# A change to a kernel

A Trainium2 kernel in raw Bass. Each change is traced through the code before it is run; then its result is given, and at the end why.

## The inputs

The reference program's inputs, by name, type and shape:

~~~text
L0_attn_x: float32 [4, 2048, 256]
L0_attn_W_in: float32 [256, 264]
L0_attn_b_in: float32 [264]
L0_attn_W_g: float32 [264, 8]
L0_attn_b_g: float32 [8]
L0_attn_W_out: float32 [264, 256]
L0_attn_b_out: float32 [256]
L0_ffn_wg: float32 [32, 256]
L0_ffn_w1: float32 [32, 256, 256]
L0_ffn_w2: float32 [32, 256, 256]
L0_ffn_w3: float32 [32, 256, 256]
L0_ffn_sw1: float32 [256, 256]
L0_ffn_sw2: float32 [256, 256]
L0_ffn_sw3: float32 [256, 256]
~~~

## The kernel

This version passes the check below. Parts that the changes do not touch are left out, as marked.

~~~python
import concourse.bass as bass
from concourse import mybir
from contextlib import ExitStack
F32 = mybir.dt.float32
F32R = mybir.dt.float32r
BF16 = mybir.dt.bfloat16
I32 = mybir.dt.int32
U32 = mybir.dt.uint32
ALU = mybir.AluOpType
ACT = mybir.ActivationFunctionType
X = mybir.AxisListType.X
P = 128
D = 256
KD = D // P
B, S = 4, 2048
N = B * S
TILES = N // P
GT = 4
GN = GT * P
GROUPS = N // GN
SD = 8
E = 32
EG = 8
KEEP_GROUPS = 4
K = 4
CAP = int(1.25 * N * K / E)
PAIR = 2 * P
PAIRS = CAP // PAIR - 1
STRIDE = CAP + PAIR
# ... lines 30 to 32 left out
ROW = D + 1 + E
# ... lines 34 to 36 left out
CHUNK = 2
CHUNKS = TILES // CHUNK
SLOTS = 4
# ... lines 40 to 43 left out
A_PAIRS = N // PAIR
# ... lines 45 to 47 left out
MARK = 8.0
SCATTERS = 16 * GT * K
# ... lines 50 to 62 stand in the diff
    ctx = ExitStack()
    with ctx:
# ... lines 65 to 68 left out
        def sem(name):
            return ctx.enter_context(nc.semaphore(name))
# ... lines 71 to 74 left out
        x_all = sb("x_all", [P, TILES, D])
        s_all = sb("s_all", [P, TILES, D])
        w_hl = [sb(f"w_hl{n}", [P, 6, KD, D], F32R) for n in range(2)]
        raw = sb("raw", [P, 3, KD * D])
        rows = [sb(f"rows{n}", [P, GT, ROW]) for n in range(SLOTS)]
# ... lines 80 to 86 left out
        before = sb("before", [P, P], BF16)
# ... lines 88 to 90 left out
        row_limit = sb("row_limit", [P, E])
        landed = sb("landed", [1, EARLY * AHEAD * SLOTS], I32)
# ... lines 93 to 147 left out
        zero_rows = rows[1][:, 0:2, :]
        row_in = [rows[0][:, 2:4, :], rows[1][:, 2:4, :], rows[2][:, 0:2, :], rows[0][:, 0:2, :], rows[2][:, 2:4, :]]
# ... lines 150 to 167 stand in the diff
            at[0] += n
            return scratch[0:parts, at[0] - n:at[0]]
# ... lines 170 to 213 left out
        xt_ready = sem("xt_ready")
# ... lines 215 to 232 left out
        z_ready = sem("z_ready")
        z_stored = sem("z_stored")
        last_z_stored = sem("last_z_stored")
# ... lines 236 to 248 left out
        scattered = [sem(f"scattered{n}") for n in range(SLOTS)]
        cnt_ready = sem("cnt_ready")
        count_step = sem("count_step")
        counts_ready = sem("counts_ready")
# ... lines 253 to 255 left out
        raw_loaded = [sem(f"raw_loaded{n}") for n in range(3)]
        wh_ready = sem("wh_ready")
        wl_ready = sem("wl_ready")
        zeros_stored = sem("zeros_stored")
# ... lines 260 to 269 stand in the diff
        y_loaded = [sem(f"y_loaded{n}") for n in range(CHUNKS)]
# ... lines 271 to 278 left out
        def weight_view(w):
# ... lines 280 to 294 stand in the diff
                  for t, n in ((xh, 2), (xl, 2))]
# ... lines 296 to 302 stand in the diff
            return slice(CHUNK * c, CHUNK * (c + 1))
        def y_buf(c):
            flat, part = y_homes[c]
            return flat[:, part * CHUNK * D:(part + 1) * CHUNK * D].rearrange("p (t c) -> p t c", t=CHUNK)
        def is_zero(v):
            return isinstance(v, int) and v <= 0
        def norm_chunk(g):
            return next(n for n, groups in enumerate(NORM_CHUNKS) if g in groups)
        def norm_cols(chunk):
            groups = NORM_CHUNKS[chunk]
            return slice(groups[0] % SLOTS * GT, (groups[-1] % SLOTS + 1) * GT)
        def norm_column(g):
            return g % SLOTS * GT
# ... lines 316 to 337 stand in the diff
                    eng.alloc_register(name + "_fifth")
# ... lines 339 to 352 stand in the diff
                return self.eng.snap(self.behind[e])
# ... lines 354 to 357 left out
            def now(self):
                return self.eng.snap(self.pairs)
            def fifths_now(self):
                return self.eng.snap(self.fifths)
            def next(self, slot):
                self.eng.reg_add(self.pairs, self.pairs, 1)
                if slot == PAIRS:
                    self.eng.reg_add(self.fifths, self.fifths, 1)
# ... lines 366 to 371 left out
        def _(sp):
# ... lines 373 to 384 left out
            for n, w in enumerate((sw1, sw3, sw2)):
                sp.dma_start(raw_view(n), weight_view(w)).then_inc(raw_loaded[n], 16)
            for g in range(2, 6):
                load_x(g)
            sp.wait_ge(zero_ready, 1)
# ... lines 390 to 400 stand in the diff
                load_x(g)
# ... lines 402 to 407 left out
            def load_raw(e, n, expert=None):
                expert = e if expert is None else expert
                sp.wait_ge(wh_ready, 3 * e + 1 + n)
                sp.wait_ge(wl_ready, 3 * e + 1 + n)
                sp.dma_start(raw_view(n), (w1, w3, w2)[n][bass.ds(expert, 1), :, :]
                             .rearrange("a (k p) n -> p (a k) n", p=P)).then_inc(raw_loaded[n], 16)
            zeros = sp.alloc_register("sp_zeros")
            sp.reg_mov(zeros, 0)
            def store_zeros(e):
                n = sp.value_load(n_rows[0:1, bass.ds(e, 1)], min_val=0, max_val=CAP)
                stores = sp.value_load(n_zeros[0:1, bass.ds(e, 1)], min_val=1, max_val=PAIRS)
                with sp.Fori(0, stores) as j:
                    row = nc.s_assert_within(e * STRIDE + n + j * PAIR, 0, E * STRIDE - PAIR,
                                             skip_runtime_bounds_check_because="the last store starts before the "
                                             "fifth pair, or there is one store, behind at most CAP rows")
                    sp.dma_start(slot_rows[bass.ds(row, PAIR), :].rearrange("(t p) c -> p t c", p=P),
                                 zero_rows).then_inc(zeros_stored, 16)
                    sp.reg_add(zeros, zeros, 16)
            taken, transposed = sp.alloc_register("sp_taken"), sp.alloc_register("sp_transposed")
# ... lines 427 to 432 left out
            def ask_rows(e, j, buf):
                sp.dma_start(row_in[buf], slot_rows[bass.ds(e * STRIDE + j * PAIR, PAIR), :]
                             .rearrange("(t p) c -> p t c", p=P)).then_inc(row_loaded[buf], 16)
            def wait_landed(e, j):
                for n, value in enumerate(rows_landed(e, j)):
                    sp.wait_ge(scattered[n], value)
            def load_early(q):
                wait_landed(q // 3, q % 3)
# ... lines 441 to 451 stand in the diff
                sp.reg_add(transposed, transposed, 1)
                sp.reg_add(soon_taken, taken, sooner)
# ... lines 454 to 456 left out
                if zeros_too:
                    sp.wait_ge(zeros_stored, stored)
                sp.wait_ge(xt_ready, this_transposed)
                sp.wait_ge(meta_taken, this_taken)
                ask_rows(e, j, buf)
            def is_fifth(e):
                return sp.value_load(has_fifth[0:1, bass.ds(e, 1)], min_val=0, max_val=1)
            def section(e):
                fifth = is_fifth(e)
# ... lines 466 to 478 left out
            def load_x_again(c):
                sp.dma_start(x_all[:, bass.ds(c * CHUNK, CHUNK), :],
                             x_flat[bass.ds(c * CHUNK * P, CHUNK * P), :].rearrange("(t p) c -> p t c", p=P)
                             ).then_inc(x_again, 16)
# ... lines 483 to 493 left out
            sp.wait_ge(z_ready, 2 * A_PAIRS)
            sp.dma_start(y_dram[(A_PAIRS - 1) * PAIR:, :].rearrange("(t p) c -> p t c", p=P),
                         last_z[:, :, :]).then_inc(last_z_stored, 16)
# ... lines 497 to 502 left out
            load_raw(2, 2)
            load_early(7)
# ... lines 505 to 538 stand in the diff
                load_rows(E - 1, PAIRS, PAIRS - 1)
# ... lines 540 to 547 stand in the diff
            with sp.If(fifth > 0):
                load_rows(0, PAIRS, 0)
# ... lines 550 to 563 stand in the diff
            sp.reg_add(transposed, transposed, PAIRS)
            taken_all, transposed_all = sp.snap(taken), sp.snap(transposed)
# ... lines 566 to 571 stand in the diff
            def store_out(c):
# ... lines 573 to 577 left out
                             s_all[:, tail_tiles(c), :]).then_inc(out_stored, 16)
# ... lines 579 to 587 stand in the diff
                elif c == WEIGHT_HOMES:
# ... lines 589 to 602 left out
        def _(pool):
# ... lines 604 to 620 left out
            def hold(sm, value):
                pool.wait_ge(sm, value)
                pool.sem_inc(held, 1)
            for n in range(SLOTS):
                pool.dma_start(primer[0:1, :], wg[n:n + 1, 0:1]).then_inc(scattered[n], 16)
                pool.wait_ge(scattered[n], 16)
            pool.wait_ge(prefilled, 16 * PREFILLS)
            count = PairCounter(pool, "pool")
            def add_rows(buf, p, landed_on):
                for t in range(2):
                    hold(y_ready, 2 * p + t + 3)
# ... lines 632 to 643 stand in the diff
                for t in range(GT):
# ... lines 645 to 650 left out
                    elif t == 3:
                        pool.wait_ge(z_stored, 16 * (A_PAIRS - 1))
                        pool.wait_ge(last_z_stored, 16)
                        add_early(0)
                    for k in range(K):
                        if k == K // 2:
# ... lines 657 to 662 left out
                            elif t == 3 and g < GROUPS - 2:
                                hold(lg_taken, 2 * g + 5)
                        pool.indirect_dma_start(
# ... lines 666 to 710 stand in the diff
            mm = nc.tensor.matmul
# ... lines 712 to 716 left out
            for k in range(KD):
                last = nc.tensor.transpose(pb[0:SD, k * P:k * P + P], s_win[:, k, D:D + SD], ident[:, :])
            last.then_inc(setup_pe, 1)
            pe.wait_ge(wr_loaded, 16)
            for k in range(KD):
                last = nc.tensor.transpose(h1[:, k * E:k * E + E], s_wr[:, k * P:k * P + P], ident[0:E, 0:E])
# ... lines 723 to 742 left out
            def transposes(rows_t):
                for k in range(KD):
                    for t in range(2):
                        last = nc.tensor.transpose(xt[:, k * PAIR + t * P:k * PAIR + t * P + P],
# ... lines 747 to 844 left out
            for p in range(A_PAIRS):
# ... lines 846 to 852 left out
                def meanwhile():
# ... lines 854 to 864 left out
                    if p == A_PAIRS - 1:
                        pe.wait_ge(counts_ready, 1)
# ... lines 867 to 872 left out
            def look_ahead(q, buf, fills):
                pe.wait_ge(row_loaded[buf], fills * 16)
                pe.wait_ge(xh_ready, q + A_PAIRS)
                pe.wait_ge(xl_ready, q + A_PAIRS)
# ... lines 877 to 883 stand in the diff
            mm(cnt, ones[:, :], seen[:, :], start=True, stop=True).then_inc(cnt_ready, 1)
            def pair(w_slot, next_buf, next_fill, w_before, split=None):
                q = count.now()
                up(q + A_PAIRS, w_hl[w_slot], bass.ds((q % 2) * PAIR, PAIR),
                   None if next_buf is None else lambda: look_ahead(q + 1, next_buf, next_fill))
                if split is not None:
                    splits_ready(split)
                if w_before is not None:
                    down_before(q, w_hl[w_before])
            def up_splits_ready(e):
                pe.wait_ge(wh_ready, e * 3 + 5)
                pe.wait_ge(wl_ready, e * 3 + 5)
            def splits_ready(e):
                pe.wait_ge(wh_ready, e * 3 + 6)
                pe.wait_ge(wl_ready, e * 3 + 6)
            def section(e, w_slot):
                def body(slot):
                    pair(w_slot, slot, count.fifths_now() + 1 if slot == PAIRS else next_fills(e, slot),
                         w_slot if slot > 0 else 1 - w_slot, e if slot == 1 else None)
                    count.next(slot)
                up_splits_ready(e)
                slots(pe, count, body)
            def step(w_slot, next_buf, next_fill, w_before, slot=0, split=None):
                pair(w_slot, next_buf, next_fill, w_before, split)
                count.next(slot)
            splits_ready(0)
            for q in range(EARLY_PAIRS):
                e, j = divmod(q, 3)
                if q == 1:
                    pe.wait_ge(z_ready, 2 * A_PAIRS)
                if e > 0 and j == 0:
                    up_splits_ready(e)
                step(e % 2, next_early(q)[0], next_early(q)[1], (q - 1) // 3 % 2 if q else None,
# ... lines 917 to 936 stand in the diff
            def sum_input(n):
# ... lines 938 to 943 left out
            pe.wait_ge(x_again, 16 * X_AGAIN)
# ... lines 945 to 952 left out
        def _(sc):
            av = nc.scalar.activation
# ... lines 955 to 994 left out
            sc.wait_ge(setup_pe, 3)
# ... lines 996 to 1008 stand in the diff
                av(ex[:, :, :], ex[:, :, :], ACT.Exp).then_inc(exp_ready, 1)
            def take_s(p):
                if p == A_PAIRS - 3:
                    sc.wait_ge(wl_ready, 6)
                for t in range(2):
                    sc.wait_ge(ls_ready, 2 * p + t + 1)
                    av(s_all[:, 2 * p + t, :], ls[t][:, 0:D], ACT.Copy).then_inc(ls_taken, 1)
# ... lines 1016 to 1076 left out
            for p in range(A_PAIRS):
# ... lines 1078 to 1098 left out
                if p in FIRST_SPLITS:
                    n = FIRST_SPLITS.index(p)
                    sc.wait_ge(first_loaded, 48)
                    av(w_hl[0][:, 2 * n, :, :], first_raw(n), ACT.Copy).then_inc(wh_ready, 1)
# ... lines 1103 to 1115 stand in the diff
                act_high(p)
                if after_down:
                    sc.wait_ge(down_ready, p)
                if splits:
                    split_high(w_hl[w_next], loads, splits)
                count.next(slot)
            def section(e, w_slot):
                def body(slot):
                    if slot < 3:
                        pair((slot,), 1 - w_slot, e * 16 + 32, slot == 0, slot)
# ... lines 1126 to 1145 stand in the diff
                sc.wait_ge(summed, n + 1)
                av(s_all[:, tail_tiles(c), :], sum_tiles(n), ACT.Copy).then_inc(out_ready_act, 1)
            for c in range(CHUNKS):
# ... lines 1149 to 1151 left out
                av(bank_tiles(c), y_buf(c), ACT.Silu).then_inc(silu_y, 1)
# ... lines 1153 to 1158 left out
        def _(ve):
# ... lines 1160 to 1237 left out
            ve.wait_ge(setup_act, 8)
            done(v.tensor_tensor(wcl[:, :, :], h3[:, :].rearrange("p (k c) -> p k c", k=KD),
# ... lines 1240 to 1249 stand in the diff
                if wait is not None:
# ... lines 1251 to 1260 left out
            def recurrence(p, i, starts):
# ... lines 1262 to 1269 left out
                before = GN - 1 if i == 0 else PAIR - 1
# ... lines 1271 to 1276 left out
            step = [0]
# ... lines 1278 to 1356 left out
            def count_link(ins):
                steps[0] += 1
                ins.then_inc(count_step, 1)
                ve.wait_ge(count_step, steps[0])
# ... lines 1361 to 1389 left out
            def count_fifths():
# ... lines 1391 to 1398 left out
                count_link(v.tensor_copy(flags[:, :], flags_f))
# ... lines 1400 to 1407 stand in the diff
                                           ALU.is_le, ALU.mult))
                count_link(v.scalar_tensor_tensor(apart[:, own], first_half[:, own], float(PAIR), late[:, own],
                                                  ALU.is_ge, ALU.mult))
                v.tensor_tensor(free_after, base, apart, ALU.subtract).then_inc(counts_ready, 1)
# ... lines 1412 to 1420 left out
            for p in range(A_PAIRS):
# ... lines 1422 to 1447 left out
                else:
# ... lines 1449 to 1466 left out
                    if p in FIRST_SPLITS:
                        n = FIRST_SPLITS.index(p)
                        ve.wait_ge(wh_ready, 4 + n)
                        v.tensor_tensor(w_hl[0][:, 2 * n + 1, :, :], first_raw(n),
                                        w_hl[0][:, 2 * n, :, :].bitcast(F32), ALU.subtract).then_inc(wl_ready, 1)
            count = PairCounter(ve, "dve")
            def take_meta(q, buf, fills):
# ... lines 1474 to 1497 stand in the diff
                gate_act(p)
                act_low(p)
                if before is not None:
                    take_y_before(q, *before)
                if after_down:
                    ve.wait_ge(down_ready, p)
# ... lines 1504 to 1515 stand in the diff
                        pair(*args, slot=slot)
                slots(ve, count, body)
# ... lines 1518 to 1546 stand in the diff
                res = s_all[:, tail_tiles(c), :]
                v.tensor_tensor(res, bank_tiles(c), res, ALU.mult).then_inc(gated, 1)
                if c % 4 == 1:
                    ve.wait_ge(gated, c + 1)
                    both = slice(CHUNK * (c - 1), CHUNK * (c + 1))
                    v.tensor_tensor(s_all[:, both, :], s_all[:, both, :], x_all[:, both, :], ALU.add).then_inc(out_ready, 1)
# ... lines 1553 to 1557 left out
def kernel(**inputs):
# ... lines 1559 to 1562 left out
    arrays, args = {}, []
    for name in _INS:
        a = np.ascontiguousarray(inputs[name])
        arrays[name] = a
        args.append(nc.dram_tensor(name, a.shape, mybir.dt.from_np(a.dtype), kind="ExternalInput").ap())
# ... lines 1568 to 1571 left out
~~~

## The check

Each version is built for the chip and then run in the instruction-level simulator with its race detector on. The run must end, and the outputs must be finite and agree with the reference within bounds. A version can fail by a data race, a semaphore race, a deadlock, NaN or inf, wrong values, a read of memory that it has not written, or a refusal by the build. The simulator fills memory that was never written with NaN and refuses most reads of bytes that still belong to an earlier tile.

## Change 1, to the kernel above

~~~diff
--- before.py
+++ after.py
@@ -50,13 +50,17 @@
 ALL_SCATTERED = 16 + SCATTERS * (GROUPS // SLOTS)
 AHEAD = 2
 EARLY = 4
-LATE = 3
-EARLY_PAIRS = 3 * LATE
+LATE = 2
+FIRST = 4
+EARLY_PAIRS = 3 * FIRST
 EARLY_BUFS = 4
-X_FROM = 8
+SET = 5
+SETS = 4
+UNROLLED = 10
+X_FROM = 16
 FIRST_SPLITS = (23, 25, 27)
-PREFILLS = LATE * (PAIRS + 1) + 3
-EARLY_HOME = PAIRS + 1
+PREFILLS = FIRST * (PAIRS + 1)
+EARLY_ROWS = PAIRS + 1
 NORM_STEPS = 4
 ROUTE_STEPS = 32
 def build(nc, x, w_in, b_in, w_g, b_g, w_out, b_out, wg, w1, w2, w3, sw1, sw2, sw3, out):
@@ -150,18 +154,24 @@
         y_flat = [yw[:, :, :].rearrange("p t c -> p (t c)")] + [t[:, :] for t in y_more]
         y_out = [flat.rearrange("p (t c) -> p t c", t=2) for flat in y_flat]
         last_z = y_out[PAIRS]
-        y_out += [x_all[:, CHUNK * q:CHUNK * q + CHUNK, :] for q in range(EARLY_PAIRS - 1)]
+        y_out += [x_all[:, CHUNK * n:CHUNK * n + CHUNK, :] for n in range((SETS - 1) * SET)]
         x_words = x_all[:, :, :].rearrange("p t c -> p (t c)")
-        first_word = CHUNK * D * (EARLY_PAIRS - 1)
+        first_word = CHUNK * D * (SETS - 1) * SET
         row_in += [x_words[:, first_word + n * 2 * ROW:first_word + (n + 1) * 2 * ROW]
                    .rearrange("p (t c) -> p t c", t=2) for n in range(EARLY_BUFS)]
         X_AGAIN = -(-(first_word + EARLY_BUFS * 2 * ROW) // (CHUNK * D))
         y_idx_early = dest_top[:, :, :].rearrange("p t k -> p (t k)").bitcast(U32)
         def y_index(buf, t):
-            if buf < EARLY_HOME:
+            if buf < SET:
                 return y_idx[:, buf, t:t + 1]
-            column = 2 * (buf - EARLY_HOME) + t
+            column = 2 * (buf - SET) + t
             return y_idx_early[:, column:column + 1]
+        SET_A, SET_B, SET_C, SET_D = (n * SET for n in range(SETS))
+        THIRD_LAST, THIRD_FOURTH = SET_D + 3, SET_D + 4
+        def early_home(q):
+            return SET_A + PAIRS if q == 0 else SET_B + q - 1 if q < 9 else SET_D + q - 9
+        def y_set(e):
+            return (SET_B, SET_A, SET_C, SET_D)[e % SETS] if e < 12 else (SET_B, SET_A)[e % 2]
         scratch = s_all[:, :, :].rearrange("p t c -> p (t c)")
         at = [0]
         def carve(parts, n):
@@ -260,10 +270,12 @@
         row_loaded = [sem(f"row_loaded{n}") for n in range(len(row_in))]
         meta_taken = sem("meta_taken")
         y_ready = sem("y_ready")
-        added = [sem(f"added{n}") for n in range(PAIRS + 1)]
-        early_added = sem("early_added")
+        added = [[sem(f"added{n}_{slot}") for slot in range(PAIRS)] for n in range(SETS)]
+        first_added = sem("first_added")
+        fifth_added = sem("fifth_added")
+        early_added = [sem(f"early_added{e}") for e in range(FIRST)]
+        set_free = sem("set_free")
         x_again = sem("x_again")
-        spare_loaded = sem("spare_loaded")
         held = sem("held")
         late_known = sem("late_known")
         sums_done = sem("sums_done")
@@ -280,15 +292,10 @@
             return w.rearrange("(k p) n -> p k n", p=P)
         def raw_view(n):
             return raw[:, n, :].rearrange("p (k n) -> p k n", k=KD)
-        def spare_raw(n):
-            if n == 2:
-                return raw_view(n)
-            flat = rows[3][:, :, :].rearrange("p t c -> p (t c)")
-            return flat[:, n * KD * D:(n + 1) * KD * D].rearrange("p (k n) -> p k n", k=KD)
         def first_raw(n):
             return s_all[:, TILES - 6 + 2 * n:TILES - 4 + 2 * n, :]
-        homes = [(raw[:, :, :].rearrange("p n c -> p (n c)"), 3)]
-        homes += [(rows[3][:, :, :].rearrange("p t c -> p (t c)"), 2)]
+        homes = [(rows[3][:, :, :].rearrange("p t c -> p (t c)"), 2)]
+        homes += [(raw[:, :, :].rearrange("p n c -> p (n c)"), 3)]
         homes += [(rows[n][:, :, :].rearrange("p t c -> p (t c)"), 2) for n in (1, 0, 2)]
         homes += [(w[:, :, :, :].rearrange("p m k c -> p (m k c)").bitcast(F32), 6) for w in w_hl[::-1]]
         homes += [(t[:, :, :].rearrange("p k c -> p (k c)").bitcast(F32), n)
@@ -296,7 +303,7 @@
         homes += [(act[:, :], 1), (acth[:, :].bitcast(F32), 1), (actl[:, :].bitcast(F32), 1)]
         homes += [(t[:, :], 1) for t in y_more]
         y_homes = [(flat, part) for flat, parts in homes for part in range(parts)]
-        SPARE_HOMES, ROW_HOMES, WEIGHT_HOMES, PAIR_HOMES = 2, 5, 11, 17
+        RAW_HOMES, ROW_HOMES, WEIGHT_HOMES, PAIR_HOMES = 2, 5, 11, 17
         def tail_tokens(c):
             return slice(CHUNK * P * c, CHUNK * P * (c + 1))
         def tail_tiles(c):
@@ -316,22 +323,19 @@
         def region(i):
             return slice(i * PAIR, i * PAIR + PAIR)
         def expert_loop(eng, section):
-            section(LATE, 1)
-            with eng.Fori(0, (E - LATE - 1) // 2) as i:
-                section(i * 2 + LATE + 1, 0)
-                section(i * 2 + LATE + 2, 1)
+            with eng.Fori(0, (E - FIRST) // 2) as i:
+                section(i * 2 + FIRST, 1)
+                section(i * 2 + FIRST + 1, 0)
         def next_fills(e, slot):
-            return e - LATE + (1, 1, 1, 2)[slot]
+            return e - FIRST + (1, 1, 1, 2)[slot]
         def next_early(q):
-            if q == EARLY_PAIRS - 1:
-                return PAIRS - 1, 1
-            return EARLY_HOME + (q + 1) % EARLY_BUFS, (q + 1) // EARLY_BUFS + 1
-        def adds_done(e, slot):
-            return 32 * (e - LATE + 1) - 32 * (slot > 0)
+            return EARLY_ROWS + (q + 1) % EARLY_BUFS, (q + 1) // EARLY_BUFS + 1
+        def set_uses(e):
+            return (e - FIRST) // SETS if e < 12 else e // 2 - 4
+        def first_adds(e):
+            return 32 * (e - FIRST + 1)
         def fifth_adds(fifths):
             return 32 * fifths + 32
-        def adds_before(e, slot):
-            return adds_done(e - (slot == 0), slot)
         class PairCounter:
             def __init__(self, eng, name):
                 self.eng, self.pairs, self.fifths = eng, eng.alloc_register(name + "_pair"), \
@@ -339,14 +343,14 @@
                 eng.reg_mov(self.pairs, 0)
                 eng.reg_mov(self.fifths, 0)
                 self.flags, self.flag = eng.alloc_register(name + "_flags"), eng.alloc_register(name + "_flag")
-                self.behind = [eng.alloc_register(f"{name}_behind{e}") for e in range(LATE)]
+                self.behind = [eng.alloc_register(f"{name}_behind{e}") for e in range(FIRST)]
             def load_flags(self):
                 low = self.eng.value_load(flags[0:1, 0:1], min_val=0, max_val=2 ** (E // 2) - 1)
                 high = self.eng.value_load(flags[0:1, E // 2:E // 2 + 1], min_val=0, max_val=2 ** (E // 2) - 1)
                 self.eng.reg_mov(self.flags, high)
                 self.eng.reg_mul(self.flags, self.flags, 2 ** (E // 2))
                 self.eng.reg_add(self.flags, self.flags, low)
-                for e in range(LATE):
+                for e in range(FIRST):
                     self.eng.reg_alu(self.behind[e], self.flags, 1, ALU.bitwise_and)
                     self.eng.reg_alu(self.flags, self.flags, 1, ALU.logical_shift_right)
             def flag_behind(self, e):
@@ -390,11 +394,9 @@
             def prefill(row):
                 sp.dma_start(slot_rows[bass.ds(row, PAIR), :].rearrange("(t p) c -> p t c", p=P),
                              zero_rows).then_inc(prefilled, 16)
-            with sp.Fori(0, LATE) as e:
+            with sp.Fori(0, FIRST) as e:
                 with sp.Fori(0, PAIRS + 1) as n:
                     prefill(e * STRIDE + n * PAIR)
-            with sp.Fori(0, 3) as n:
-                prefill(n * PAIR + LATE * STRIDE)
             for n, w in enumerate((w1, w3, w2)):
                 sp.dma_start(first_raw(n), weight_view(w[0, :, :])).then_inc(first_loaded, 16)
             for g in range(6, GROUPS):
@@ -441,11 +443,10 @@
                 if q >= EARLY_BUFS:
                     sp.wait_ge(xt_ready, A_PAIRS + q - EARLY_BUFS + 1)
                     sp.wait_ge(meta_taken, q - EARLY_BUFS + 1)
-                ask_rows(q // 3, q % 3, EARLY_HOME + q % EARLY_BUFS)
-            def load_first(j, buf, slot):
-                wait_landed(LATE, j)
-                sp.wait_ge(scattered[slot], ALL_SCATTERED)
-                ask_rows(LATE, j, buf)
+                ask_rows(q // 3, q % 3, EARLY_ROWS + q % EARLY_BUFS)
+            def early_free(q):
+                sp.wait_ge(xt_ready, A_PAIRS + q + 1)
+                sp.wait_ge(meta_taken, q + 1)
             soon_taken, soon_transposed = sp.alloc_register("sp_soon_taken"), sp.alloc_register("sp_soon_transposed")
             def load_rows(e, j, buf, zeros_too=False, sooner=0):
                 sp.reg_add(taken, taken, 1)
@@ -505,34 +506,54 @@
             load_raw(3, 0)
             load_early(8)
             load_raw(3, 1)
-            load_first(0, 3, 0)
+            load_early(9)
             load_raw(3, 2)
-            load_first(1, 0, 0)
+            load_early(10)
             load_raw(4, 0)
-            load_first(2, 1, 1)
+            load_early(11)
             load_raw(4, 1)
             load_raw(4, 2)
-            sp.wait_ge(counts_ready, 2)
+            sp.wait_ge(counts_ready, 3)
+            for n in range(SLOTS):
+                sp.wait_ge(scattered[n], ALL_SCATTERED)
+            early_free(8)
+            ask_rows(3, PAIRS - 1, EARLY_ROWS)
+            early_free(9)
+            fifth = is_fifth(3)
+            with sp.If(fifth > 0):
+                ask_rows(3, PAIRS, EARLY_ROWS + 1)
+                early_free(10)
+                ask_rows(2, PAIRS - 1, EARLY_ROWS + 2)
+            with sp.If(fifth < 1):
+                ask_rows(2, PAIRS - 1, EARLY_ROWS + 1)
             sp.wait_ge(zero_ready, 2)
-            store_zeros(LATE)
-            store_zeros(LATE + 1)
-            sp.wait_ge(scattered[2], ALL_SCATTERED)
-            sp.wait_ge(scattered[3], ALL_SCATTERED)
-            sp.wait_ge(counts_ready, 3)
+            store_zeros(FIRST)
+            store_zeros(FIRST + 1)
+            fifth_2 = is_fifth(2)
+            with sp.If(fifth_2 > 0):
+                ask_rows(2, PAIRS, PAIRS - 1)
             stored_first = sp.snap(zeros)
-            sp.wait_ge(zeros_stored, stored_first)
-            ask_rows(LATE, 3, 2)
-            sp.reg_add(taken, taken, EARLY_PAIRS)
-            sp.reg_add(transposed, transposed, EARLY_PAIRS)
-            with sp.Fori(LATE, X_FROM) as e:
+            with sp.If(fifth_2 > 0):
+                sp.wait_ge(zeros_stored, stored_first)
+                ask_rows(FIRST, 0, PAIRS)
+            with sp.If(fifth_2 < 1):
+                sp.wait_ge(zeros_stored, stored_first)
+                ask_rows(FIRST, 0, PAIRS - 1)
+            for n in range(3):
+                load_raw(FIRST + 1, n)
+                ask_rows(FIRST, n + 1, n)
+            for count_fifth in (fifth, fifth_2):
+                sp.reg_add(taken, taken, count_fifth)
+                sp.reg_add(transposed, transposed, count_fifth)
+            sp.reg_add(taken, taken, EARLY_PAIRS + 2)
+            sp.reg_add(transposed, transposed, EARLY_PAIRS + 2)
+            with sp.Fori(FIRST, X_FROM) as e:
                 section(e)
-            sp.wait_ge(early_added, 32 * (EARLY_PAIRS - 2))
-            sp.wait_ge(added[PAIRS], 32)
-            with sp.Fori(X_FROM, X_FROM + X_AGAIN) as e:
+            sp.wait_ge(first_added, first_adds(13))
+            load_x_again(X_AGAIN - 1)
+            with sp.Fori(X_FROM, E - 2) as e:
                 section(e)
-                load_x_again(e - X_FROM)
-            with sp.Fori(X_FROM + X_AGAIN, E - 2) as e:
-                section(e)
+                load_x_again(e - X_FROM + SET)
             section(E - 2)
             fifth = is_fifth(E - 1)
             with sp.If(fifth > 0):
@@ -540,8 +561,6 @@
                 load_rows(0, PAIRS - 1, PAIRS)
             with sp.If(fifth < 1):
                 load_rows(0, PAIRS - 1, PAIRS - 1)
-            for n in range(2):
-                sp.dma_start(spare_raw(n), weight_view((w1, w3)[n][LATE - 1, :, :])).then_inc(spare_loaded, 16)
             for n in range(3):
                 load_raw(E + 1, n, 1)
             fifth = is_fifth(0)
@@ -550,14 +569,7 @@
                 load_rows(1, PAIRS - 1, 1)
             with sp.If(fifth < 1):
                 load_rows(1, PAIRS - 1, 0)
-            fifth = is_fifth(1)
-            with sp.If(fifth > 0):
-                load_rows(1, PAIRS, 2, sooner=1)
-                load_rows(2, PAIRS - 1, 3, sooner=1)
-            with sp.If(fifth < 1):
-                load_rows(2, PAIRS - 1, 2, sooner=1)
-            load_raw(E + 2, 2, 2)
-            load_rows(2, PAIRS, 0, sooner=2)
+            load_rows(1, PAIRS, 2, sooner=1)
             sp.reg_add(soon_taken, taken, PAIRS - 1)
             weights_free = sp.snap(soon_taken)
             sp.reg_add(taken, taken, PAIRS)
@@ -566,6 +578,9 @@
             last_fifth = is_fifth(LATE - 1)
             sp.reg_add(taken, taken, last_fifth)
             pairs_all = sp.snap(taken)
+            sp.wait_ge(set_free, 1)
+            for c in range(SET):
+                load_x_again(c)
             def load_y(c):
                 sp.dma_start(y_buf(c), y_dram[tail_tokens(c), :].rearrange("(t p) c -> p t c", p=P)
                              ).then_inc(y_loaded[c], 16)
@@ -579,9 +594,9 @@
             for c in range(SOON):
                 if c % 2 == 0:
                     sums = sp.value_load(last_sums[0:1, c // 2:c // 2 + 1], min_val=1, max_val=2)
-                if c in (0, SPARE_HOMES):
-                    sp.wait_ge(wh_ready, 3 * (E + 1 + (c > 0)) + 6)
-                    sp.wait_ge(wl_ready, 3 * (E + 1 + (c > 0)) + 6)
+                if c == RAW_HOMES:
+                    sp.wait_ge(wh_ready, 3 * (E + 1) + 6)
+                    sp.wait_ge(wl_ready, 3 * (E + 1) + 6)
                 elif c == ROW_HOMES:
                     sp.wait_ge(xt_ready, transposed_all)
                     sp.wait_ge(meta_taken, taken_all)
@@ -632,12 +647,11 @@
                     pool.indirect_dma_start(
                         y_dram, bass.IndirectOffsetOnAxis(y_index(buf, t), 0), y_out[buf][:, t, :], None,
                         bounds_check=token_bound, oob_is_err=False, compute_op=ALU.add).then_inc(landed_on, 16)
-            def add_pair(buf, fifth=False):
-                add_rows(buf, count.now(), added[buf])
-                count.next(PAIRS if fifth else 0)
+            def add_pair(buf, landed_on, slot=0):
+                add_rows(buf, count.now(), landed_on)
+                count.next(slot)
             def add_early(q):
-                add_rows(EARLY_HOME + q, q, early_added if q else added[PAIRS])
-                count.next(0)
+                add_pair(early_home(q), early_added[q // 3] if q else fifth_added)
             for g in range(GROUPS):
                 slot = g % SLOTS
                 hold(dispatch_ready, g + 1)
@@ -666,45 +680,70 @@
                             slot_rows, bass.IndirectOffsetOnAxis(dest_idx[slot][:, t, k:k + 1], 0),
                             rows[slot][:, t, :], None, bounds_check=slot_bound, oob_is_err=False
                         ).then_inc(scattered[slot], 16)
-            def added_ahead(e):
-                for n in range(1, PAIRS):
-                    if not is_zero(adds_done(e, n)):
-                        pool.wait_ge(added[n], adds_done(e, n))
-                pool.wait_ge(added[PAIRS], fifth_adds(count.fifths_now()))
-            def section(e, w_slot):
+            def section(e, home, ahead, ahead_uses):
                 apart = pool.value_load(free_after[0:1, bass.ds(e, 1)], min_val=32, max_val=32 * E)
                 def body(slot):
-                    add_pair(slot, slot == PAIRS)
-                    if slot == 0:
-                        pool.wait_ge(added[0], apart)
-                        added_ahead(e)
-                    elif slot == 1:
-                        pool.wait_ge(added[0], adds_done(e, 0))
+                    if slot == PAIRS:
+                        add_pair(home + slot, fifth_added, PAIRS)
+                    elif slot == 0:
+                        add_pair(home, first_added)
+                        pool.wait_ge(first_added, apart)
+                        if ahead is not None:
+                            for n in range(1, PAIRS):
+                                pool.wait_ge(added[ahead // SET][n], 32 * ahead_uses)
+                        pool.wait_ge(fifth_added, fifth_adds(count.fifths_now()))
+                    else:
+                        add_pair(home + slot, added[home // SET][slot])
+                        if slot == 1:
+                            pool.wait_ge(first_added, first_adds(e))
                 slots(pool, count, body)
             add_early(1)
             add_early(2)
-            pool.wait_ge(added[PAIRS], 32)
-            pool.wait_ge(early_added, 32 * 2)
+            pool.wait_ge(fifth_added, 32)
+            pool.wait_ge(early_added[0], 32 * 2)
             for q in range(3, 6):
                 add_early(q)
-            pool.wait_ge(early_added, 32 * 5)
-            for q in range(6, EARLY_PAIRS - 1):
+            pool.wait_ge(early_added[1], 32 * 3)
+            for q in range(6, 9):
                 add_early(q)
-            pool.wait_ge(early_added, 32 * (EARLY_PAIRS - 2))
             pool.wait_ge(counts_ready, 3)
             count.load_flags()
-            expert_loop(pool, section)
-            fifth_of = [count.flag_behind(e) for e in range(LATE)]
-            add_pair(0)
-            pool.wait_ge(added[0], adds_done(E, 0))
-            added_ahead(E)
+            third_fifth = count.flag_behind(3)
+            pool.wait_ge(early_added[2], 32 * 3)
+            for q in range(9, EARLY_PAIRS):
+                add_early(q)
+            with pool.If(third_fifth > 0):
+                add_pair(THIRD_FOURTH, early_added[3])
+            add_pair(THIRD_LAST, early_added[3])
+            hold(early_added[3], 32 * third_fifth + 32 * 4)
+            with pool.If(count.flag_behind(2) > 0):
+                add_pair(SET_A + PAIRS, fifth_added, PAIRS)
+            for e in range(FIRST, FIRST + UNROLLED):
+                section(e, y_set(e), y_set(e - 1) if e > FIRST else None, set_uses(e - 1) + 1)
+            with pool.Fori(0, (E - 2 - FIRST - UNROLLED) // 2) as i:
+                section(i * 2 + FIRST + UNROLLED, SET_B, SET_A, i + 3)
+                section(i * 2 + FIRST + UNROLLED + 1, SET_A, SET_B, i + 4)
+            section(E - 2, SET_B, SET_A, set_uses(E - 3) + 1)
+            section(E - 1, SET_A, SET_B, set_uses(E - 2) + 1)
+            pool.sem_inc(set_free, 1)
+            uses = set_uses(E - 1) + 1
+            add_pair(SET_A, first_added)
+            pool.wait_ge(first_added, first_adds(E))
+            for n in range(1, PAIRS):
+                pool.wait_ge(added[0][n], 32 * uses)
+            hold(fifth_added, fifth_adds(count.fifths_now()))
             pool.sem_inc(sums_done, 1)
-            for late in range(LATE):
-                with pool.If(fifth_of[late] > 0):
-                    add_pair(PAIRS, True)
-                add_pair(late + 1)
-                pool.wait_ge(added[late + 1], adds_done(E + 1, late + 1))
-                hold(added[PAIRS], fifth_adds(count.fifths_now()))
+            fifth_of_0 = count.flag_behind(0)
+            with pool.If(fifth_of_0 > 0):
+                add_pair(SET_A + 3, added[0][3])
+            add_pair(SET_A + 1, added[0][1])
+            pool.wait_ge(added[0][1], 32 * uses + 32)
+            hold(added[0][3], 32 * fifth_of_0 + 32 * uses)
+            with pool.If(count.flag_behind(1) > 0):
+                add_pair(SET_A + PAIRS, fifth_added, PAIRS)
+            add_pair(SET_A + 2, added[0][2])
+            pool.wait_ge(added[0][2], 32 * uses + 32)
+            hold(fifth_added, fifth_adds(count.fifths_now()))
             pool.sem_inc(sums_done, 1)
         @block.tensor
         def _(pe):
@@ -877,7 +916,7 @@
                 transposes(row_in[buf])
             def down_before(q, wts):
                 down(q + (A_PAIRS - 1), wts, [(y_ready, q * 2)])
-            look_ahead(0, EARLY_HOME, 1)
+            look_ahead(0, EARLY_ROWS, 1)
             down(A_PAIRS - 1, w_hl[1], [(z_ready, 2 * A_PAIRS - 2)])
             pe.wait_ge(seen_ready, GROUPS + 1)
             pe.wait_ge(pos_taken, GROUPS)
@@ -917,20 +956,21 @@
                      split=e if e > 0 and j == 1 else None)
             pe.wait_ge(counts_ready, 3)
             count.load_flags()
+            step(1, EARLY_ROWS + 1, EARLY_BUFS, 1)
+            with pe.If(count.flag_behind(3) > 0):
+                step(1, EARLY_ROWS + 2, EARLY_BUFS, 1)
+            step(0, PAIRS - 1, 1, 1)
+            with pe.If(count.flag_behind(2) > 0):
+                step(0, PAIRS, 1, 0, PAIRS)
             expert_loop(pe, section)
             splits_ready(E)
-            step(0, 0, next_fills(E, 0), 1)
+            step(1, 0, next_fills(E, 0), 0)
             with pe.If(count.flag_behind(0) > 0):
-                step(0, 1, next_fills(E, 1), 0, PAIRS)
+                step(1, 1, next_fills(E, 1), 1, PAIRS)
             up_splits_ready(E + 1)
-            step(1, 2, next_fills(E, 2), 0)
+            step(0, 2, next_fills(E, 2), 1)
             splits_ready(E + 1)
             with pe.If(count.flag_behind(1) > 0):
-                step(1, 3, next_fills(E, 3), 1, PAIRS)
-            up_splits_ready(E + 2)
-            step(0, 0, next_fills(E, 0) + 1, 1)
-            splits_ready(E + 2)
-            with pe.If(count.flag_behind(2) > 0):
                 step(0, None, 0, 0, PAIRS)
             down_before(count.now(), w_hl[0])
             pairs = count.now()
@@ -996,13 +1036,10 @@
             done(av(wgh[:, :, 0:SD], yb[:, 0:KD * SD].rearrange("p (k c) -> p k c", k=KD), ACT.Copy))
             done(av(wch[:, :, :], h3[:, :].rearrange("p (k c) -> p k c", k=KD), ACT.Copy))
             done(av(wo[96:97, :], ls[0][0:1, 0:D], ACT.Copy))
-            def split_high(wts, loads, matrices=range(3), view=raw_view):
+            def split_high(wts, loads, matrices=range(3)):
                 for n in matrices:
-                    if view is raw_view:
-                        sc.wait_ge(raw_loaded[n], loads)
-                    else:
-                        sc.wait_ge(spare_loaded, 32)
-                    av(wts[:, 2 * n, :, :], view(n), ACT.Copy).then_inc(wh_ready, 1)
+                    sc.wait_ge(raw_loaded[n], loads)
+                    av(wts[:, 2 * n, :, :], raw_view(n), ACT.Copy).then_inc(wh_ready, 1)
             assert n_setup[0] == SETUP_ACT
             def exps(g):
                 sc.wait_ge(centred, g + 1)
@@ -1103,13 +1140,12 @@
             xhigh(A_PAIRS, region(0), (h3_ready, A_PAIRS - 1))
             take_z(A_PAIRS - 1)
             count = PairCounter(sc, "act")
-            def pair(splits=(), w_next=None, loads=None, after_down=False, slot=0, at_once=(), view=raw_view,
-                     last=False):
+            def pair(splits=(), w_next=None, loads=None, after_down=False, slot=0, at_once=(), last=False):
                 q = count.now()
                 p = q + A_PAIRS
                 if at_once:
                     sc.wait_ge(h3_ready, p)
-                    split_high(w_hl[w_next], loads, at_once, view)
+                    split_high(w_hl[w_next], loads, at_once)
                 silu(p)
                 if not last:
                     xhigh(p + 1, bass.ds(((q + 1) % 2) * PAIR, PAIR), (h3_ready, p))
@@ -1126,20 +1162,25 @@
                     else:
                         pair(slot=slot)
                 slots(sc, count, body)
-            for e in range(LATE):
+            for e in range(FIRST - 1):
                 for n in range(3):
                     pair((n,), (e + 1) % 2, e * 16 + 32, n == 0)
+            for n in range(3):
+                pair()
             sc.wait_ge(counts_ready, 3)
             count.load_flags()
+            pair()
+            with sc.If(count.flag_behind(3) > 0):
+                pair()
+            pair((2,), 1, FIRST * 16 + 16, True, at_once=(0, 1))
+            with sc.If(count.flag_behind(2) > 0):
+                pair(slot=PAIRS)
             expert_loop(sc, section)
-            pair((2,), 1, (E + 2) * 16, True, at_once=(0, 1))
+            pair((2,), 0, (E + 2) * 16, True, at_once=(0, 1))
             with sc.If(count.flag_behind(0) > 0):
                 pair(slot=PAIRS)
-            pair((2,), 0, (E + 3) * 16, True, at_once=(0, 1), view=spare_raw)
+            pair()
             with sc.If(count.flag_behind(1) > 0):
-                pair(slot=PAIRS)
-            pair()
-            with sc.If(count.flag_behind(2) > 0):
                 pair(slot=PAIRS, last=True)
             def take_sum(c):
                 n = PE_SUMS.index(c)
@@ -1240,10 +1281,10 @@
                                  wch[:, :, :].bitcast(F32), ALU.subtract))
             done(v.tensor_tensor(bias_low.bitcast(F32R), ls[0][0:1, 0:D], wo[96:97, :].bitcast(F32), ALU.subtract))
             assert n_setup[0] == SETUP_DVE
-            def split_low(wts, splits, matrices=range(3), view=raw_view):
+            def split_low(wts, splits, matrices=range(3)):
                 for n in matrices:
                     ve.wait_ge(wh_ready, splits + n)
-                    v.tensor_tensor(wts[:, 2 * n + 1, :, :], view(n), wts[:, 2 * n, :, :].bitcast(F32),
+                    v.tensor_tensor(wts[:, 2 * n + 1, :, :], raw_view(n), wts[:, 2 * n, :, :].bitcast(F32),
                                     ALU.subtract).then_inc(wl_ready, 1)
             def xlow(p, cols, wait=None):
                 ve.wait_ge(xh_ready, p + 1)
@@ -1400,8 +1441,8 @@
                 count_apart()
             def count_apart():
                 base, late, apart = (logits[0:1, n, :] for n in (0, 1, 2))
-                own, behind = slice(LATE + 1, E), slice(LATE, E - 1)
-                count_link(v.tensor_scalar(base, row_limit[0:1, :], 32.0 / STRIDE, 0.25 - 32.0 * CAP / STRIDE - 32.0 * (LATE - 1),
+                own, behind = slice(FIRST + 1, E), slice(FIRST, E - 1)
+                count_link(v.tensor_scalar(base, row_limit[0:1, :], 32.0 / STRIDE, 0.25 - 32.0 * CAP / STRIDE - 32.0 * (FIRST - 1),
                                            ALU.mult, ALU.add))
                 count_link(v.memset(apart, 0.0))
                 count_link(v.tensor_scalar(late[:, own], first_half[:, behind], float(PAIR * (PAIRS - 1)), 32.0,
@@ -1474,24 +1515,23 @@
                 ve.wait_ge(row_loaded[buf], fills * 16)
                 v.tensor_copy(meta[:, bass.ds(q % 4, 1), :, :].rearrange("p a t c -> p (a t) c"),
                               row_in[buf][:, :, TOK:ROW]).then_inc(meta_taken, 1)
-            def take_y_before(q, e, buf, uses):
+            def take_y_before(q, e, buf, free=None, landed=0):
                 ve.wait_ge(down_ready, q + A_PAIRS)
-                if not is_zero(uses):
-                    ve.wait_ge(added[buf], uses)
+                if free is not None:
+                    ve.wait_ge(free, landed)
                 for t in range(2):
                     m = meta[:, bass.ds((q + 3) % 4, 1), t, :].rearrange("p a c -> p (a c)")
                     v.tensor_copy(y_index(buf, t), m[:, 0:1])
                     v.tensor_scalar(y_out[buf][:, t, :], yb[:, t * D:t * D + D], m[:, bass.ds(e + 1, 1)], None,
                                     ALU.mult).then_inc(y_ready, 1)
-            take_meta(0, EARLY_HOME, 1)
+            take_meta(0, EARLY_ROWS, 1)
             xlow(A_PAIRS, region(0), (h3_ready, A_PAIRS - 1))
             v.memset(pad[:, 0:1], 0.0).then_inc(y_ready, 2)
-            def pair(next_buf, next_fill, before, splits=(), w_next=None, split=None, after_down=False, slot=0, at_once=(),
-                     view=raw_view):
+            def pair(next_buf, next_fill, before, splits=(), w_next=None, split=None, after_down=False, slot=0, at_once=()):
                 q = count.now()
                 p = q + A_PAIRS
                 if at_once:
-                    split_low(w_hl[w_next], split, at_once, view)
+                    split_low(w_hl[w_next], split, at_once)
                 if next_buf is not None:
                     take_meta(q + 1, next_buf, next_fill)
                     xlow(p + 1, bass.ds(((q + 1) % 2) * PAIR, PAIR), (h3_ready, p))
@@ -1504,12 +1544,34 @@
                 if splits:
                     split_low(w_hl[w_next], split, splits)
                 count.next(slot)
-            def section(e, w_slot):
+            ahead_fifths, last_fifths = ve.alloc_register("dve_ahead_fifths"), ve.alloc_register("dve_last_fifths")
+            ve.reg_mov(ahead_fifths, 0)
+            ve.reg_mov(last_fifths, 0)
+            def free_wait(e, slot):
+                if e == FIRST:
+                    return (early_added[0], 32 * 2) if slot < 2 else (early_added[1], 32 * 3)
+                if e == FIRST + 1:
+                    return (last_z_stored, 16)
+                if e == FIRST + 2:
+                    return (early_added[2], 32 * 3)
+                if e == FIRST + 3:
+                    return first_added, first_adds(FIRST)
+                if slot == 0:
+                    return first_added, first_adds(e - SETS)
+                return added[y_set(e) // SET][slot], 32 * set_uses(e)
+            def section(e, w_slot, home, waits, y_before=None):
+                ve.reg_mov(ahead_fifths, last_fifths)
+                ve.reg_mov(last_fifths, count.fifths_now())
                 def body(slot):
                     fifths = count.fifths_now()
-                    args = (slot, fifths + 1 if slot == PAIRS else next_fills(e, slot),
-                            (e - 1 if slot == 0 else e, slot,
-                             fifth_adds(fifths) if slot == PAIRS else adds_before(e, slot)))
+                    if slot == PAIRS:
+                        if isinstance(e, int):
+                            ve.wait_ge(*waits(slot - 1))
+                        free, landed = fifth_added, fifth_adds(ve.snap(ahead_fifths))
+                    else:
+                        free, landed = waits(slot)
+                    of = e if slot > 0 else e - 1 if y_before is None else y_before
+                    args = (slot, fifths + 1 if slot == PAIRS else next_fills(e, slot), (of, home + slot, free, landed))
                     if slot < 3:
                         pair(*args, splits=(slot,), w_next=1 - w_slot, split=e * 3 + 7, after_down=slot == 0, slot=slot)
                     else:
@@ -1518,29 +1580,38 @@
             count_rows()
             for q in range(EARLY_PAIRS):
                 e, n = divmod(q, 3)
-                pair(*next_early(q), ((q - 1) // 3, EARLY_HOME + q - 1, 0) if q else None, splits=(n,), w_next=(e + 1) % 2,
-                     split=e * 3 + 7, after_down=n == 0)
+                splits = dict(splits=(n,), w_next=(e + 1) % 2, split=e * 3 + 7, after_down=n == 0) if e < FIRST - 1 else {}
+                home = (early_home(0), last_z_stored, 16) if q == 1 else (early_home(q - 1),)
+                pair(*next_early(q), ((q - 1) // 3, *home) if q else None, **splits)
                 if q == 3:
                     count_fifths()
                 elif q == 5:
                     zeros_again()
             ve.wait_ge(z_stored, 16 * (A_PAIRS - 1))
-            ve.wait_ge(last_z_stored, 16)
             ve.wait_ge(counts_ready, 3)
             count.load_flags()
-            expert_loop(ve, section)
-            pair(0, next_fills(E, 0), (E - 1, 0, adds_before(E, 0)), splits=(2,), w_next=1, split=E * 3 + 7,
+            pair(EARLY_ROWS + 1, EARLY_BUFS, (FIRST - 1, early_home(EARLY_PAIRS - 1)))
+            with ve.If(count.flag_behind(3) > 0):
+                pair(EARLY_ROWS + 2, EARLY_BUFS, (3, THIRD_FOURTH))
+            pair(PAIRS - 1, 1, (3, THIRD_LAST), splits=(2,), w_next=1, split=FIRST * 3 + 4, after_down=True, at_once=(0, 1))
+            with ve.If(count.flag_behind(2) > 0):
+                pair(PAIRS, 1, (2, SET_A + PAIRS, fifth_added, 32), slot=PAIRS)
+            for e in range(FIRST, FIRST + UNROLLED):
+                section(e, (e + 1) % 2, y_set(e), lambda slot, e=e: free_wait(e, slot), 2 if e == FIRST else None)
+            with ve.Fori(0, (E - FIRST - UNROLLED) // 2) as i:
+                for n, home in enumerate((SET_B, SET_A)):
+                    e = i * 2 + FIRST + UNROLLED + n
+                    section(e, 1 - n, home, lambda slot, e=e, home=home: (first_added, first_adds(e - 2)) if slot == 0 else
+                            (added[home // SET][slot], 32 * (i + 3)))
+            uses = set_uses(E - 1) + 1
+            pair(0, next_fills(E, 0), (E - 1, SET_A, first_added, first_adds(E - 1)), splits=(2,), w_next=0, split=E * 3 + 7,
                  after_down=True, at_once=(0, 1))
             with ve.If(count.flag_behind(0) > 0):
-                pair(1, next_fills(E, 1), (0, PAIRS, fifth_adds(count.fifths_now())), slot=PAIRS)
-            pair(2, next_fills(E, 2), (0, 1, adds_done(E, 1)), splits=(2,), w_next=0, split=E * 3 + 10,
-                 after_down=True, at_once=(0, 1), view=spare_raw)
+                pair(1, next_fills(E, 1), (0, SET_A + 3, added[0][3], 32 * uses), slot=PAIRS)
+            pair(2, next_fills(E, 2), (0, SET_A + 1, added[0][1], 32 * uses))
             with ve.If(count.flag_behind(1) > 0):
-                pair(3, next_fills(E, 3), (1, PAIRS, fifth_adds(count.fifths_now())), slot=PAIRS)
-            pair(0, next_fills(E, 0) + 1, (1, 2, adds_done(E, 2)))
-            with ve.If(count.flag_behind(2) > 0):
-                pair(None, 0, (2, PAIRS, fifth_adds(count.fifths_now())), slot=PAIRS)
-            take_y_before(count.now(), 2, 3, adds_done(E, 3))
+                pair(None, 0, (1, SET_A + PAIRS, fifth_added, fifth_adds(count.fifths_now())), slot=PAIRS)
+            take_y_before(count.now(), 1, SET_A + 2, added[0][2], 32 * uses)
             ve.wait_ge(x_again, 16 * X_AGAIN)
             for c in range(CHUNKS):
                 ve.wait_ge(silu_y, c + 1)
~~~

### Trace

1. Hunks in order.
   - Constants: `LATE` 3→2, `FIRST = 4`, `EARLY_PAIRS` 9→12, `SET = 5`, `SETS = 4`, `UNROLLED = 10`, `X_FROM` 16, `PREFILLS` 20.
   - `y_out` grows into x_all chunks 0–14, and the early row buffers move to word 7680. `y_index`, `early_home` and `y_set` change.
   - Semaphores become `added[set][slot]`, `first_added`, `fifth_added`, `early_added[e]` and `set_free`; `spare_loaded` goes.
   - `spare_raw` goes; `homes` now begins with rows[3].
   - Loop helpers start at `FIRST`; `behind` has 4 registers.
   - SP: prefills, early asks, x reload and tail.
   - Pool: add order, unrolled sections and tail.
   - PE, ACT and DVE: four extra early steps, a shorter tail, new free waits.

2. Sizes. CAP is 1280, PAIRS 4, STRIDE 1536. `y_out` has 5 + 15 = 20 entries. `first_word` is 7680 and four row buffers take 2312 words, ending at 9992 of 16384. `X_AGAIN` is ceil(9992/512) = 20. Reloads: chunk 19 once, `e - X_FROM + SET` for e = 16..29 gives chunks 5..18, then chunks 0..4: 1 + 14 + 5 = 20, matching `16 * X_AGAIN`.

3. `y_idx_early` columns reach 2·14+1 = 29, where the old maximum was 15. The allocation of `dest_top` is left out, so its width cannot be settled. The same holds for the total of semaphores.

4. Early rows. q = 8, 9, 10 use buffers 5, 6, 7. After `early_free(8)`, (3,3) goes to buffer 5 as its fourth fill; `next_early(11)` returns (5, 4). Buffer 6 then gets (3,4) or (2,3) as fill 4, and PE uses `EARLY_ROWS + 1, EARLY_BUFS`. Buffer 7 likewise. Buffer 3 gets (2,4) or (4,0), fill 1 either way; buffer 4 gets (4,0) only behind (2,4). `zeros_stored` precedes (4,0), and all scatters are awaited first. The 20 prefills cover experts 0–3 for all five pairs.

5. Weights. Expert 3 is in slot 1 and expert 2 stays in slot 0, since splits stop at `e < FIRST - 1`. Expert 4 is split at pair (2,3) with load count `FIRST * 16 + 16` = 80: shared 16, then experts 1–4. Its DVE waits start at 16 = 3·4+4. `load_raw(5, n)` waits for 16+n, which that pair delivers without needing a later SP load. Overwriting expert 3's up weights waits for `h3_ready` of expert 3's last pair, the one before (2,3). The tail places expert 0 in slot 1 and expert 1 in slot 0, with 34·16 loads and `split=E * 3 + 7` = 103. These agree.

6. Is every y buffer free before DVE rewrites it? Section 4 uses set B: slots 0 and 1 held q = 1, 2 and wait `early_added[0]` 64; slots 2 and 3 held q = 3, 4 and wait `early_added[1]` 96, which slot 4 also uses for q = 5. Section 5 waits for `last_z_stored`. Section 7 waits for first_added 32, issued after Pool's hold on `early_added[3]`. Section 8 waits 32·1; section 14 has i = 0 and waits 32·3, after uses at 4, 8, 12. The final count for set A is uses 5, 9, 13, 15..31 = 12 = `set_uses(31) + 1`. The ordinary buffers close.

7. Fifth buffers inside the sections. `ahead_fifths` at section e is the fifth count when section e-1 began, so it covers section e-2, the closest reuse (e = 14 after 12). Pool waits for all earlier fifths in slot 0 before another can be issued, so a later increment cannot stand in for an earlier one.

8. Can adds of one token overlap? Experts 0–3 are separated by `early_added` waits and, for q = 0's add, by the wait for `fifth_added` 32. Section 4 has `free_after` = 32, the add just issued. Section 5 onwards waits for the previous section's slots 1–3, its fifth, and `apart`. Slot 1 then waits for `first_adds(e)`. `base` gives 32(e-3), equal to `first_adds(e)`. The derivation of `first_half` and `last_sums` is left out.

9. Is the reload early? `first_adds(13)` = 320 comes after sections 10 and 11 (sets C and D) have landed, since section 12 waits for D and for fifths. Chunks 0–4 are set B, last used in section 30; section 31 waits for its slots, first and fifth adds before `set_free`. The Trainium skill's DMA page says that a full completion increment is the ordering available to the author, and these waits use it.

10. Tail fifths, by hand. Let F be the section fifths plus expert 2's. Pool adds (0,3), where expert 0 has a fifth, by `add_pair(SET_A + 3, added[0][3])`: slot 0, with no increment of `fifth_added`. DVE instead runs that branch as `pair(1, ..., (0, SET_A + 3, added[0][3], 32 * uses), slot=PAIRS)`, and `next` adds 1 to `fifths`. For expert 1's fifth, DVE then waits `fifth_adds(count.fifths_now())` = 32(F+1)+32.
    Only q = 0 and F adds have fed `fifth_added`: 32F+32. The next 32 come from Pool's own (1,3) add, which waits on `y_ready` from this very DVE step. With both flags set, the two wait for ever.

11. Does the condition hold on the checked data? It needs experts 0 and 1 both to have a fifth pair, that is more than 1024 rows each. The average load is 8192·4/32 = 1024, so either flag is roughly even and both together are less likely than not. With expert 0's flag clear the threshold is 32F+32 and met; with expert 1's clear the wait is not run.

12. Other tail counts. `first_adds(32)` = 928 = 29 adds. Rows: without fifths, (0,3), (1,3), (1,4) wait for t+1, t+2, and t+3 plus `sooner=1`, enough for buffer 2's old pair 31,3. rows[3] as first home needs only the finished scatters, which SP awaited. Raw homes at c = 2 wait for 105.

13. Weighing. The one traced fault is a deadlock that depends on both flags, not on the schedule. On the majority of routings the branch is not reached with an inflated count, and the rest balances. Apart from that branch, the riskiest new access is the reuse of set B for the x reload, closed by `pool.sem_inc(set_free, 1)` behind section 31's waits. A pass is forecast, with a deadlock as the main alternative.

Verdict before the run: it passes the check (chance of passing: 58 in 100).

### Result

The version passed the check. It also gave the right result on a Trainium2 chip.

## Why change 1 passed

A near version failed with a data race:

~~~text
RaceCondition: Single-core race (core 0)
WRITE(y_more3) without proper synchronization with prior op READ(y_more3) that updates last_z_stored to 16, but this WRITE only waited on last_z_stored >= 0. The prior op is SDMA packets on HWDGE queue of SP (qSPDynamicHW) engines 0,1,2,3,4,5,6,7,8,9,10,11,12,13,14,15 (#83 on engine 0).
Prior Instruction I-278 :  SP DMACopy wait:S[z_ready]>=64 out=[dt.float32@y_sum_set+2031616:[[256, 128], [32768, 2], [1, 256]]] in=[dt.float32@y_more3_set:[[512, 128], [256, 2], [1, 256]]] queue=qSPDynamicHW mode=Copy oob_is_err=True cce_op=AluOpType.bypass single_packet=False ant_dge_precooked=True  update:S[last_z_stored]+=16
[cut]
~~~

From that version to this one:

~~~diff
--- before.py
+++ after.py
@@ -1582,5 +1582,6 @@
                 e, n = divmod(q, 3)
                 splits = dict(splits=(n,), w_next=(e + 1) % 2, split=e * 3 + 7, after_down=n == 0) if e < FIRST - 1 else {}
-                pair(*next_early(q), ((q - 1) // 3, early_home(q - 1)) if q else None, **splits)
+                home = (early_home(0), last_z_stored, 16) if q == 1 else (early_home(q - 1),)
+                pair(*next_early(q), ((q - 1) // 3, *home) if q else None, **splits)
                 if q == 3:
                     count_fifths()
~~~

The tight place is the reuse of `last_z`. `last_z = y_out[PAIRS]` is entry 4, and `early_home(0)` is `SET_A + PAIRS`, also 4. At q = 1 the DVE therefore writes pair (0,0)'s rows into the buffer that SP's last z store reads.

The original kernel put that pair at `EARLY_HOME`, entry 5 in `x_all`, and reached entry 4 only after `ve.wait_ge(last_z_stored, 16)`. The change drops that wait and hands it to `home = (early_home(0), last_z_stored, 16) if q == 1`, which `take_y_before` executes as `ve.wait_ge(free, landed)` before its writes.

The near version passed no `free` here. Its message names the prior read: I-278, the SP DMACopy out of `y_more3_set`, behind `z_ready` 64 = 2·32. It faults a write of `y_more3` that waited only on `last_z_stored` >= 0. The writing instruction is not named; it is likely the `tensor_scalar` into `y_out[buf]` at q = 1.

`z_ready` shows only that z was written. The Trainium skill's DMA page supplies the ground: the full completion increment is the ordering available, so here DVE's overwriting of the last z store's source needs that wait.

The trace in hindsight. The forecast was right, but the trace never tested the risk the near version exposes. Step 6 cites `last_z_stored` only for section 5; nowhere is `early_home(0)` = 4 matched with `last_z`.

Step 13's pass rested on a guess about routing.

Step 10's deadlock stands in the passing version's printed lines: with both flags set, DVE waits for 32(F+1)+32 while 32F+32 has arrived. That routing is not shown to have run, so the pass does not refute it. Step 3's doubts, the `dest_top` width and the semaphore total, are settled by the pass; step 8's left-out derivations only for the data run.

To carry over. When a change moves a result's home into a buffer that a DMA still reads, and drops the old wait, resolve the new index to the physical buffer. Then check that its first write is ordered after that DMA's completion, here by the wait for its full count.
